# A change to a kernel

A Trainium2 kernel in Tile for eight cores. Each change is traced through the code before it is run; then its result is given, and at the end why.

## The inputs

From the reference program:

~~~python
kernel_name = 'mk_conv_seq_d2_conv_nhwc96_6575f0'
~~~

The reference program's inputs, by name, type and shape, before any split over the cores:

~~~text
x: bfloat16 [4, 128, 96, 96]
L0_conv_g_w: bfloat16 [64, 128]
L0_conv_g_b: bfloat16 [64]
L0_conv_theta_w: bfloat16 [64, 128]
L0_conv_theta_b: bfloat16 [64]
L0_conv_phi_w: bfloat16 [64, 128]
L0_conv_phi_b: bfloat16 [64]
L0_conv_W_w: bfloat16 [128, 64]
L0_conv_W_b: bfloat16 [128]
L0_conv_bn_gamma: bfloat16 [128]
L0_conv_bn_beta: bfloat16 [128]
L0_conv_bn_mean: bfloat16 [128]
L0_conv_bn_var: bfloat16 [128]
L1_conv_g_w: bfloat16 [64, 128]
L1_conv_g_b: bfloat16 [64]
L1_conv_theta_w: bfloat16 [64, 128]
L1_conv_theta_b: bfloat16 [64]
L1_conv_phi_w: bfloat16 [64, 128]
L1_conv_phi_b: bfloat16 [64]
L1_conv_W_w: bfloat16 [128, 64]
L1_conv_W_b: bfloat16 [128]
L1_conv_bn_gamma: bfloat16 [128]
L1_conv_bn_beta: bfloat16 [128]
L1_conv_bn_mean: bfloat16 [128]
L1_conv_bn_var: bfloat16 [128]
~~~

## The kernel

This version passes the check below. Lines that stand in the diff are not repeated here, as marked.

~~~python
import concourse.bass as bass
import concourse.tile as tile
from concourse import mybir
from concourse.libnrt import (
    PhysicalAddress,
    get_dma_mask_from_physical,
    logical_to_physical_core_id,
)
from concourse.masks import make_identity
BF16 = mybir.dt.bfloat16
F32 = mybir.dt.float32
# ... lines 12 to 45 stand in the diff
        xmid = [xs, x2]
        ov = cp.tile([C, 8, HQ], BF16, name="ov")
# ... lines 48 to 203 stand in the diff
                    nid = arm.node_id_4 & 1
                    phys = [logical_to_physical_core_id(base + q, nid, trn_type="TRN2") for q in range(8)]
# ... lines 206 to 328 stand in the diff
~~~

## The check

Each version is built for the chip and then run in the instruction-level simulator with its race detector on. The run must end, and the outputs must be finite and agree with the reference within bounds. A version can fail by a data race, a semaphore race, a deadlock, NaN or inf, wrong values, a read of memory that it has not written, or a refusal by the build. The simulator fills memory that was never written with NaN and refuses most reads of bytes that still belong to an earlier tile. Tile gives a tile its slot at its first write; tiles of one tag take their slots in the order in which the code first writes them, while other ready work may be reordered; a deadlock over slots is found when the kernel is built.

## Change 1, to the kernel above

~~~diff
--- before.py
+++ after.py
@@ -12,34 +12,77 @@
 ALU = mybir.AluOpType
 AX = mybir.AxisListType
 ACTF = mybir.ActivationFunctionType
-PSUM = bass.MemoryType.PSUM
+ENG = mybir.EngineType
 C, CI, H, W = 128, 64, 96, 96
 HQ = 48 * 96
-NCH = 9
-CH = 512
 SHIFT = 32.0
 GW = 66
-PIECES = [(256, [0, 1, 2]), (128, [3, 4]), (256, [5, 6, 7, 8])]
-PIECE_W = [w + len(t) * GW for w, t in PIECES]
-PAIR_COL = {"a": (0, 0), "bc": (0, 128), "de": (1, 0), "fg": (2, 0), "hi": (2, 128)}
-PAIR_TILES = {"a": (0, 0), "bc": (1, 2), "de": (3, 4), "fg": (5, 6), "hi": (7, 8)}
-ORDER = [("bc", 0), ("de", 0), ("fg", 0), ("hi", 0), ("a", 2), ("bc", 1), ("de", 1), ("fg", 1), ("hi", 1)]
-ORDER1 = [("bc", 0), ("de", 0), ("bc", 1), ("a", 2), ("de", 1), ("fg", 0), ("hi", 0), ("fg", 1), ("hi", 1)]
+PIECES = [[0, 1, 2], [3, 4], [5, 6, 7, 8]]
+PIECE_OF = {t: k for k, ts in enumerate(PIECES) for t in ts}
+PIECE_W = [len(t) * (128 + GW) for t in PIECES]
+HALF = [0, 0, 1, 0, 1, 0, 1, 0, 1]
+CHUNKS = [[(512 * c, 512) for c in range(9)], [(512 * c, 512) for c in range(8)] + [(4096, 256), (4352, 256)]]
 def input_shard_spec():
     return {}
+def half_of(side, t):
+    return 1 if (side == 1 and t == 0) else HALF[t]
+def make_groups():
+    seq = []
+    def add(l, ch, side, tiles):
+        seq.extend([(l, ch, side, t)] for t in tiles)
+    a_pair = lambda l, ch: seq.extend([[(l, ch, 0, 0)], [(l, ch, 1, 0)]])
+    L = 0
+    for pr in ((1, 2), (3, 4), (5, 6), (7, 8)):
+        for ch in (0, 1):
+            add(L, ch, 0, pr)
+    for ch in (0, 1):
+        a_pair(L, ch)
+    for pr in ((1, 2), (3, 4), (5, 6), (7, 8)):
+        for ch in (0, 1):
+            add(L, ch, 1, pr)
+    for ch in range(2, 9):
+        add(L, ch, 0, range(1, 9))
+        a_pair(L, ch)
+        add(L, ch, 1, range(1, 9))
+    L = 1
+    for ch in (0, 1):
+        add(L, ch, 0, range(1, 5))
+        a_pair(L, ch)
+        add(L, ch, 1, range(1, 5))
+    for ch in (0, 1):
+        add(L, ch, 0, range(5, 9))
+    for ch in (0, 1):
+        add(L, ch, 1, range(5, 9))
+    for ch in range(2, 8):
+        add(L, ch, 0, range(1, 9))
+        a_pair(L, ch)
+        add(L, ch, 1, range(1, 9))
+    groups = [seq[0:1]]
+    i, n = 1, 3
+    while i < len(seq):
+        groups.append(seq[i:i + n])
+        i += n
+        n = 5 - n
+    for ch in (8, 9):
+        lo = [(L, ch, 0, t) for t in (0, 1, 3, 5, 7)] + [(L, ch, 1, t) for t in (1, 3, 5, 7)]
+        hi = [(L, ch, 1, t) for t in (0, 2, 4, 6, 8)] + [(L, ch, 0, t) for t in (2, 4, 6, 8)]
+        bl = [lo[j:j + 2] for j in range(0, 9, 2)]
+        bh = [hi[j:j + 2] for j in range(0, 9, 2)]
+        banks = [b for p in zip(bl, bh) for b in p]
+        groups += [banks[0:3], banks[3:5], banks[5:8], banks[8:10]]
+    return groups
 def kernel(tc, ins, outs):
     nc = tc.nc
     out = outs[0]
     x_in = ins["x"]
-    pid = nc.sync.partition_id()
-    groups = [list(range(8))]
+    all8 = [list(range(8))]
     with (
         tc.sbuf_pool(name="const", bufs=1) as cp,
         tc.sbuf_pool(name="work", bufs=2) as wp,
-        tc.sbuf_pool(name="pp", bufs=4) as pp,
-        tc.psum_pool(name="ps_s", bufs=2) as ps_s,
+        tc.sbuf_pool(name="pp", bufs=7) as pp,
+        tc.psum_pool(name="ps_s", bufs=1) as ps_s,
         tc.psum_pool(name="ps_acc", bufs=1) as ps_acc,
-        tc.psum_pool(name="ps_m", bufs=2) as ps_m,
+        tc.psum_pool(name="ps_m", bufs=1) as ps_m,
     ):
         xs = cp.tile([C, HQ], BF16, name="xs")
         x2 = cp.tile([C, HQ], BF16, name="x2")
@@ -48,156 +91,181 @@
         th = [cp.tile([128, HQ], BF16, name=f"th{l}") for l in range(2)]
         own = [[cp.tile([128, PIECE_W[k]], BF16, name=f"own{l}_{k}") for k in range(3)] for l in range(2)]
         rcv = [[cp.tile([128, PIECE_W[k]], BF16, name=f"rcv{l}_{k}") for k in range(3)] for l in range(2)]
-        phc = [[[cp.tile([128, PIECES[k][0]], BF16, name=f"phc{l}_{s}_{k}") for k in range(3)] for s in range(2)] for l in range(2)]
-        rcps = cp.tile([128, 2, NCH, 4], F32, name="rcps")
+        rca = [cp.tile([128, 128], BF16, name=f"rca{l}") for l in range(2)]
+        phc = [[[cp.tile([128, len(PIECES[k]) * 128], BF16, name=f"phc{l}_{s}_{k}") for k in range(3)] for s in range(2)] for l in range(2)]
+        rcps = cp.tile([128, 2, 10, 4], F32, name="rcps")
         negc = cp.tile([128, 1], F32, name="negc")
+        warm = cp.tile([128, 1], F32, name="warm")
         ident = cp.tile([128, 128], BF16, name="ident")
-        nc.vector.memset(negc[:], -SHIFT)
-        nc.gpsimd.memset(ov[:, 1:8, :].rearrange("p a b -> p (a b)").bitcast(F32), 0.0)
-        warm = cp.tile([128, 1], F32, name="warm")
-        epst = cp.tile([128, 1], F32, name="epst")
-        nc.vector.memset(epst[:], 1e-5)
-        b_idx = pid // 2
-        h_idx = pid % 2
-        for k in range(3):
-            src = x_in[bass.ds(b_idx, 1), :, bass.ds(h_idx * 48 + 16 * k, 16), :].rearrange("b c h w -> c (b h w)")
-            nc.sync.dma_start(out=xs[:, k * 1536:(k + 1) * 1536], in_=src)
-        make_identity(nc, ident[:])
+        dupid = cp.tile([64, 2, 64], BF16, name="dupid")
+        mhalf = cp.tile([128, 2], F32, name="mhalf")
+        veps = cp.tile([128, 2], F32, name="veps")
+        rstd = cp.tile([128, 2], F32, name="rstd")
+        mean = [cp.tile([128, 1], F32, name=f"mean{l}") for l in range(2)]
         prm = []
         for l in range(2):
+            prm.append({
+                "tp": cp.tile([128, 128], BF16, name=f"tp{l}"),
+                "gw": cp.tile([64, 128], BF16, name=f"gw{l}"),
+                "tb": cp.tile([128, 1], BF16, name=f"tb{l}"),
+                "ww": cp.tile([128, 64], BF16, name=f"ww{l}"),
+                "gb": cp.tile([64, 1], BF16, name=f"gb{l}"),
+                "bn": cp.tile([128, 5], BF16, name=f"bn{l}"),
+                "wt": cp.tile([128, 320], BF16, name=f"wt{l}"),
+                "tbf": cp.tile([128, 1], F32, name=f"tbf{l}"),
+                "inv": cp.tile([128, 1], F32, name=f"inv{l}"),
+                "wsc": cp.tile([128, 64], BF16, name=f"wsc{l}"),
+                "wT": cp.tile([64, 128], BF16, name=f"wT{l}"),
+                "dlt": cp.tile([128, 1], F32, name=f"dlt{l}"),
+                "beff": cp.tile([128, 1], F32, name=f"beff{l}"),
+            })
+        def wload(eng, l):
             g = lambda n: ins[f"L{l}_conv_{n}"][:]
-            d = {}
-            eng = nc.scalar if l == 0 else nc.gpsimd
-            d["tp"] = cp.tile([128, 128], BF16, name=f"tp{l}")
-            eng.dma_start(out=d["tp"][0:64, :], in_=g("theta_w"))
-            eng.dma_start(out=d["tp"][64:128, :], in_=g("phi_w"))
-            d["gw"] = cp.tile([64, 128], BF16, name=f"gw{l}")
-            eng.dma_start(out=d["gw"][:], in_=g("g_w"))
-            d["tb"] = cp.tile([128, 1], BF16, name=f"tb{l}")
-            eng.dma_start(out=d["tb"][0:64, :], in_=g("theta_b")[:, None])
-            eng.dma_start(out=d["tb"][64:128, :], in_=g("theta_b")[:, None])
-            d["ww"] = cp.tile([128, 64], BF16, name=f"ww{l}")
-            nc.gpsimd.dma_start(out=d["ww"][:], in_=g("W_w"))
-            d["gb"] = cp.tile([64, 1], BF16, name=f"gb{l}")
-            nc.gpsimd.dma_start(out=d["gb"][:], in_=g("g_b")[:, None])
-            d["bn"] = cp.tile([128, 5], BF16, name=f"bn{l}")
+            eng.dma_start(out=prm[l]["tp"][0:64, :], in_=g("theta_w"))
+            eng.dma_start(out=prm[l]["tp"][64:128, :], in_=g("phi_w"))
+            eng.dma_start(out=prm[l]["gw"][:], in_=g("g_w"))
+        def bload(eng, l):
+            g = lambda n: ins[f"L{l}_conv_{n}"][:]
+            for h in range(2):
+                eng.dma_start(out=prm[l]["tb"][h * 64:(h + 1) * 64, :], in_=g("theta_b")[:, None])
+        def eload(eng, l):
+            g = lambda n: ins[f"L{l}_conv_{n}"][:]
+            eng.dma_start(out=prm[l]["ww"][:], in_=g("W_w"))
+            eng.dma_start(out=prm[l]["gb"][:], in_=g("g_b")[:, None])
             for j, nm in enumerate(["W_b", "bn_gamma", "bn_beta", "bn_mean", "bn_var"]):
-                nc.gpsimd.dma_start(out=d["bn"][:, j:j + 1], in_=g(nm)[:, None])
-            prm.append(d)
+                eng.dma_start(out=prm[l]["bn"][:, j:j + 1], in_=g(nm)[:, None])
+        make_identity(nc, ident[:])
+        wload(nc.scalar, 0)
+        with tc.manual_schedule(engines={ENG.SP}):
+            for k in range(3):
+                for arm in tc.SwitchCoreId([ENG.SP], n=128):
+                    r = arm.logical % 8
+                    src = x_in[r // 2, :, (r % 2) * 48 + 16 * k:(r % 2) * 48 + 16 * k + 16, :].rearrange("c h w -> c (h w)")
+                    nc.sync.dma_start(out=xs[:, k * 1536:(k + 1) * 1536], in_=src)
+                if k == 0:
+                    bload(nc.sync, 0)
+            eload(nc.sync, 0)
+            wload(nc.sync, 1)
+            bload(nc.sync, 1)
+            eload(nc.sync, 1)
+        nc.vector.memset(negc[:], -SHIFT)
+        nc.vector.memset(rcps[:], 1.0)
         for l in range(2):
             for k in range(3):
-                nc.gpsimd.memset(own[l][k][:, PIECES[k][0]:], 1.0)
-        wts = []
+                nc.gpsimd.memset(own[l][k][:, len(PIECES[k]) * 128:], 1.0)
+        nc.gpsimd.memset(mhalf[:], -0.5)
+        def m_tile(shape, dt, name):
+            return ps_m.tile(shape, dt, name=name, tag="m")
         def prep_weights(l):
             d = prm[l]
-            r = {}
-            pt = ps_m.tile([128, 128], BF16, name="pt", tag="m")
-            nc.tensor.transpose(pt[:], d["tp"][:], ident[:])
-            r["thT"] = cp.tile([128, 2, 64], BF16, name=f"thT{l}")
-            r["pg"] = [cp.tile([128, 128], BF16, name=f"pg{l}_{hh}") for hh in range(2)]
-            for hh in range(2):
-                nc.vector.tensor_copy(r["pg"][hh][:, hh * 64:hh * 64 + 64], pt[:, 64:128])
-            for j in range(2):
-                nc.vector.tensor_copy(r["thT"][:, j, :], pt[:, 0:64])
-            pg = ps_m.tile([128, 64], BF16, name="pg", tag="m")
-            nc.tensor.transpose(pg[:], d["gw"][:], ident[0:64, 0:64])
-            for hh in range(2):
-                nc.vector.tensor_copy(r["pg"][hh][:, 64 - hh * 64:128 - hh * 64], pg[:])
-            r["tbf"] = cp.tile([128, 1], F32, name=f"tbf{l}")
-            nc.vector.tensor_copy(r["tbf"][:], d["tb"][:])
-            wts.append(r)
+            pt = m_tile([128, 192], BF16, "pt")
+            nc.tensor.transpose(pt[:, 0:128], d["tp"][:], ident[:])
+            nc.tensor.transpose(pt[:, 128:192], d["gw"][:], ident[0:64, 0:64])
+            nc.vector.tensor_copy(d["wt"][:, 0:128], pt[:, 64:192])
+            nc.vector.tensor_copy(d["wt"][:, 192:256], pt[:, 0:64])
+            nc.vector.tensor_copy(d["wt"][:, 256:320], pt[:, 0:64])
+            nc.vector.tensor_copy(d["wt"][:, 128:192], pt[:, 64:128])
+            nc.vector.tensor_copy(d["tbf"][:], d["tb"][:])
+        def prep_rstd():
+            for l in range(2):
+                nc.vector.tensor_scalar(out=veps[:, l:l + 1], in0=prm[l]["bn"][:, 4:5], scalar1=1e-5, scalar2=None, op0=ALU.add)
+            nc.gpsimd.tensor_tensor(out=rstd[:], in0=veps[:], in1=mhalf[:], op=ALU.pow)
         def prep_bn(l):
-            d, r = prm[l], wts[l]
+            d = prm[l]
             bn = d["bn"]
-            sq = cp.tile([128, 1], F32, name=f"sq{l}")
-            nc.scalar.activation(sq[:], bn[:, 4:5], ACTF.Sqrt, bias=epst[:], scale=1.0)
-            inv = cp.tile([128, 1], F32, name=f"inv{l}")
-            nc.vector.reciprocal(inv[:], sq[:])
-            nc.vector.tensor_mul(inv[:], inv[:], bn[:, 1:2])
-            wsc = cp.tile([128, 64], BF16, name=f"wsc{l}")
-            nc.vector.tensor_scalar(out=wsc[:], in0=d["ww"][:], scalar1=inv[:, 0:1], scalar2=None, op0=ALU.mult)
-            pw = ps_m.tile([64, 128], BF16, name="pw", tag="m")
-            nc.tensor.transpose(pw[:], wsc[:], ident[:])
-            r["wT"] = cp.tile([64, 128], BF16, name=f"wT{l}")
-            nc.vector.tensor_copy(r["wT"][:], pw[:])
-            pb = ps_m.tile([128, 1], F32, name="pb", tag="m")
-            nc.tensor.matmul(pb[:], lhsT=r["wT"][:], rhs=d["gb"][:], start=True, stop=True)
-            dlt = cp.tile([128, 1], F32, name=f"dlt{l}")
-            nc.vector.tensor_sub(dlt[:], bn[:, 0:1], bn[:, 3:4])
-            beff = cp.tile([128, 1], F32, name=f"beff{l}")
-            nc.vector.scalar_tensor_tensor(out=beff[:], in0=dlt[:], scalar=inv[:, 0:1], in1=bn[:, 2:3], op0=ALU.mult, op1=ALU.add)
-            nc.vector.tensor_add(beff[:], beff[:], pb[:])
-            r["beff"] = beff
+            nc.vector.tensor_mul(d["inv"][:], rstd[:, l:l + 1], bn[:, 1:2])
+            nc.vector.tensor_scalar(out=d["wsc"][:], in0=d["ww"][:], scalar1=d["inv"][:, 0:1], scalar2=None, op0=ALU.mult)
+            nc.vector.tensor_sub(d["dlt"][:], bn[:, 0:1], bn[:, 3:4])
+            nc.vector.scalar_tensor_tensor(out=d["beff"][:], in0=d["dlt"][:], scalar=d["inv"][:, 0:1], in1=bn[:, 2:3], op0=ALU.mult, op1=ALU.add)
+            pw = m_tile([64, 128], BF16, "pw")
+            nc.tensor.transpose(pw[:], d["wsc"][:], ident[:])
+            nc.vector.tensor_copy(d["wT"][:], pw[:])
+        def prep_bn2(l):
+            d = prm[l]
+            pb = m_tile([128, 1], F32, "pb")
+            nc.tensor.matmul(pb[:], lhsT=d["wT"][:], rhs=d["gb"][:], start=True, stop=True)
+            nc.vector.tensor_add(d["beff"][:], d["beff"][:], pb[:])
+        def theta_mm(l, ch, ps):
+            nc.tensor.matmul(ps, lhsT=prm[l]["wt"][:, 192:320], rhs=xmid[l][:, ch * 512:(ch + 1) * 512], start=True, stop=True)
         def theta(l, ch):
-            pth = ps_m.tile([128, CH], F32, name="pth", tag="m")
-            nc.tensor.matmul(pth[:], lhsT=wts[l]["thT"][:].rearrange("p a b -> p (a b)"), rhs=xmid[l][:, ch * CH:(ch + 1) * CH], start=True, stop=True)
-            nc.vector.tensor_scalar(out=th[l][:, ch * CH:(ch + 1) * CH], in0=pth[:], scalar1=wts[l]["tbf"][:, 0:1], scalar2=None, op0=ALU.add)
-        def xtile(l, t):
+            pth = m_tile([128, 512], F32, "pth")
+            theta_mm(l, ch, pth[:])
+            nc.vector.tensor_scalar(out=th[l][:, ch * 512:(ch + 1) * 512], in0=pth[:], scalar1=prm[l]["tbf"][:, 0:1], scalar2=None, op0=ALU.add)
+        def pcol(t):
+            k = PIECE_OF[t]
+            return k, PIECES[k].index(t)
+        def conv(l, t, ps):
             rb, cg = divmod(t, 3)
-            return xmid[l][:].rearrange("c (h w) -> c h w", w=W)[:, rb * 16:(rb + 1) * 16, cg * 32:(cg + 1) * 32]
-        mean = [None, None]
-        def kv(l, k):
-            pairs = [p for p in ("a", "bc", "de", "fg", "hi") if PAIR_COL[p][0] == k]
-            gts = []
-            for pair in pairs:
-                t0, t1 = PAIR_TILES[pair]
-                col = PAIR_COL[pair][1]
-                for hh, t in enumerate((t0, t1)):
-                    pph = ps_m.tile([128, CH], F32, name="pph", tag="m")
-                    nc.tensor.matmul(pph[:], lhsT=wts[l]["pg"][hh][:], rhs=xtile(l, t), start=True, stop=True)
-                    tmp = wp.tile([128, 128], BF16, name="tmp", tag="tmp", bufs=6)
-                    nc.vector.tensor_reduce(
-                        out=tmp[:].rearrange("p (r j) -> p r j", j=16),
-                        in_=pph[:].rearrange("p (r a j b) -> p r j a b", a=2, b=2, j=16),
-                        axis=AX.XY, op=ALU.max)
-                    hs = slice(hh * 64, hh * 64 + 64)
-                    gs = slice(64 - hh * 64, 128 - hh * 64)
-                    nc.vector.tensor_copy(own[l][k][hs, col:col + 128], tmp[hs, :])
-                    if not (pair == "a" and hh == 1):
-                        gts.append((t, tmp, gs))
-                if pair == "a":
-                    m = cp.tile([128, 1], F32, name=f"mean{l}")
-                    nc.vector.tensor_reduce(out=m[:], in_=own[l][k][:, col:col + 128], axis=AX.X, op=ALU.add)
-                    nc.vector.tensor_scalar(out=m[:], in0=m[:], scalar1=1.0 / 128, scalar2=None, op0=ALU.mult)
-                    mean[l] = m
-                nc.vector.tensor_scalar(out=phc[l][0][k][:, col:col + 128], in0=own[l][k][:, col:col + 128], scalar1=mean[l][:, 0:1], scalar2=None, op0=ALU.subtract)
-            nt = len(PIECES[k][1])
-            pgt = ps_m.tile([128, nt, 64], F32, name="pgt", tag="m")
-            for t, tmp, gs in gts:
-                nc.tensor.matmul(pgt[:, PIECES[k][1].index(t), :], lhsT=tmp[:], rhs=ident[:, gs], start=True, stop=True)
-            off = PIECES[k][0]
+            xt = xmid[l][:].rearrange("c (h w) -> c h w", w=W)[:, rb * 16:(rb + 1) * 16, cg * 32:(cg + 1) * 32]
+            nc.tensor.matmul(ps, lhsT=prm[l]["wt"][:, HALF[t] * 64:HALF[t] * 64 + 128], rhs=xt, start=True, stop=True)
+            k, j = pcol(t)
+            nc.vector.tensor_reduce(
+                out=own[l][k][:, j * 128:(j + 1) * 128].rearrange("p (r j) -> p r j", j=16),
+                in_=ps.rearrange("p (r a j b) -> p r j a b", a=2, b=2, j=16),
+                axis=AX.XY, op=ALU.max)
+            if t == 0:
+                mb = cp.tile([64, 1], F32, name=f"mb{l}")
+                mbb = cp.tile([64, 1], BF16, name=f"mbb{l}")
+                nc.vector.tensor_reduce(out=mb[:], in_=own[l][0][0:64, 0:128], axis=AX.X, op=ALU.add)
+                nc.vector.tensor_copy(mbb[:], mb[:])
+                return mbb
+        def mean_dup(l, mbb):
+            pm = m_tile([128, 1], F32, "pm")
+            nc.tensor.matmul(pm[:], lhsT=dupid[:].rearrange("p a b -> p (a b)"), rhs=mbb[:], start=True, stop=True)
+            nc.vector.tensor_copy(mean[l][:], pm[:])
+        def center(l, t0, t1):
+            k, j0 = pcol(t0)
+            _, j1 = pcol(t1)
+            sl = slice(j0 * 128, (j1 + 1) * 128)
+            nc.vector.tensor_scalar(out=phc[l][0][k][:, sl], in0=own[l][k][:, sl], scalar1=mean[l][:, 0:1], scalar2=None, op0=ALU.subtract)
+        def g_transpose(l, k):
+            nt = len(PIECES[k])
+            pgt = m_tile([128, nt, 64], F32, "pgt")
+            for j, t in enumerate(PIECES[k]):
+                gs = slice(64 - HALF[t] * 64, 128 - HALF[t] * 64)
+                nc.tensor.matmul(pgt[:, j, :], lhsT=own[l][k][:, j * 128:(j + 1) * 128], rhs=ident[:, gs], start=True, stop=True)
+            off = nt * 128
             gv = own[l][k][:, off:off + nt * GW].rearrange("p (n e) -> p n e", e=GW)
             nc.vector.tensor_copy(gv[:, :, 0:64], pgt[:])
         def gsl(l, side, t):
-            k = next(k for k in range(3) if t in PIECES[k][1])
-            off = PIECES[k][0] + PIECES[k][1].index(t) * GW
-            src = own if side == 0 else rcv
-            return src[l][k][:, off:off + 65]
-        def phl(l, side, pair, half):
-            k, col = PAIR_COL[pair]
-            return phc[l][side][k][half * 64:(half + 1) * 64, col:col + 128]
-        def step_tiles(l, st):
-            pair, side = st
-            if side == 2:
-                return [(0, 0), (1, 0)], [phl(l, 0, "a", 0), phl(l, 1, "a", 1)]
-            return [(side, t) for t in PAIR_TILES[pair]], [phl(l, side, pair, 0), phl(l, side, pair, 1)]
-        cc = tc.collective(replica_groups=groups, shared_outs=[r[:] for rr in rcv for r in rr] + [ov[:]], sems=15)
-        with cc as cc:
+            k, j = pcol(t)
+            off = len(PIECES[k]) * 128 + j * GW
+            return (own if side == 0 else rcv)[l][k][:, off:off + 65]
+        def phl(l, side, t):
+            k, j = pcol(t)
+            h = half_of(side, t)
+            return phc[l][side][k][h * 64:(h + 1) * 64, j * 128:(j + 1) * 128]
+        shared = [r[:] for rr in rcv for r in rr] + [r[:] for r in rca] + [ov[:]]
+        with tc.collective(replica_groups=all8, shared_outs=shared, sems=16) as cc:
+            def pair_mask(ps):
+                return get_dma_mask_from_physical(ps, ps ^ 1)
+            pair_bits = bin(get_dma_mask_from_physical(0, 1)).count("1")
             def exchange(l, k):
                 sem = cc.sems[l * 3 + k]
-                for arm in tc.SwitchCoreId([mybir.EngineType.Pool], n=128):
+                for arm in tc.SwitchCoreId([ENG.Pool], n=128):
                     ps = arm.pa.phys
                     pa = PhysicalAddress.from_phys(ps ^ 1)
-                    cc.remote_dma(rcv[l][k][:], own[l][k][:], remote_sem=sem, pid=pa.pnc, routing_id=pa.rid,
-                                  dma_engine_mask=get_dma_mask_from_physical(ps, ps ^ 1))
-                cc.wait_inc(sem, bin(get_dma_mask_from_physical(0, 1)).count("1"), acquire=[rcv[l][k][:]])
-            def center_rcv(l, k):
-                w = PIECES[k][0]
-                nc.vector.tensor_scalar(out=phc[l][1][k][:], in0=rcv[l][k][:, 0:w], scalar1=mean[l][:, 0:1], scalar2=None, op0=ALU.subtract)
+                    kw = dict(remote_sem=sem, pid=pa.pnc, routing_id=pa.rid, dma_engine_mask=pair_mask(ps))
+                    cc.remote_dma(rcv[l][k][:], own[l][k][:], **kw)
+                    if k == 0:
+                        cc.remote_dma(rca[l][64:128, :], own[l][0][0:64, 0:128], **kw)
+            def receive(l, k):
+                sem = cc.sems[l * 3 + k]
+                acq = [rcv[l][k][:]] + ([rca[l][64:128, :]] if k == 0 else [])
+                cc.wait_inc(sem, pair_bits * len(acq), acquire=acq)
+                nt = len(PIECES[k])
+                m = mean[l]
+                if k == 0:
+                    nc.vector.tensor_scalar(out=phc[l][1][0][64:128, 0:128], in0=rca[l][64:128, :], scalar1=m[64:128, 0:1], scalar2=None, op0=ALU.subtract)
+                c0 = 128 if k == 0 else 0
+                nc.vector.tensor_scalar(out=phc[l][1][k][:, c0:nt * 128], in0=rcv[l][k][:, c0:nt * 128], scalar1=m[:, 0:1], scalar2=None, op0=ALU.subtract)
             def send_out(ch):
                 sem = cc.sems[6 + ch]
-                sl = slice(ch * CH, (ch + 1) * CH)
-                for arm in tc.SwitchCoreId([mybir.EngineType.Pool], n=256):
+                q0, qn = CHUNKS[1][ch]
+                sl = slice(q0, q0 + qn)
+                dst = out.rearrange("b c (t h) w -> c b t (h w)", t=2)
+                src = ov[:].rearrange("p (b t) q -> p b t q", t=2)
+                for arm in tc.SwitchCoreId([ENG.Pool, ENG.SP], n=256):
                     lg = arm.logical
                     base = lg - lg % 8
                     r = lg % 8
@@ -206,123 +274,228 @@
                     if r == 0:
                         tot = sum(bin(get_dma_mask_from_physical(phys[q], phys[0])).count("1") for q in range(1, 8))
                         cc.wait_inc(sem, tot, acquire=[ov[:, 1:8, sl]])
+                        for t in range(2):
+                            nc.sync.dma_start(out=dst[:, :, t, sl], in_=src[:, :, t, sl])
                     else:
                         pa = PhysicalAddress.from_phys(phys[0])
                         cc.remote_dma(ov[:, r, sl], ov[:, 0, sl], remote_sem=sem, pid=pa.pnc, routing_id=pa.rid,
                                       dma_engine_mask=get_dma_mask_from_physical(phys[r], phys[0]))
-                dst = out.rearrange("b c (t h) w -> c b t (h w)", t=2)
-                src = ov[:].rearrange("p (b t) q -> p b t q", t=2)
-                for t in range(2):
-                    nc.sync.dma_start(out=dst[:, :, t, sl], in_=src[:, :, t, sl])
-            state = {}
+            groups = make_groups()
+            n = len(groups)
+            s_ps, p_sb = {}, {}
+            received = set()
+            total = {}
+            for g in groups:
+                for b in g:
+                    for v in b:
+                        total[v[:2]] = total.get(v[:2], 0) + 1
+            def ensure(i):
+                if i >= n:
+                    return
+                for b in groups[i]:
+                    for (l, ch, side, t) in b:
+                        key = (l, PIECE_OF[t])
+                        if side == 1 and key not in received:
+                            received.add(key)
+                            receive(*key)
+            def width(g):
+                return len(g[0]) * CHUNKS[g[0][0][0]][g[0][0][1]][1]
             def qk(i):
-                l, ch, st = steps[i]
-                _, ph = step_tiles(l, st)
-                s = ps_s.tile([128, 2, CH], F32, name="s", tag="s")
-                state[i] = s
-                for hh in range(2):
-                    nc.tensor.matmul(s[:, hh, :], lhsT=ph[hh], rhs=th[l][hh * 64:(hh + 1) * 64, ch * CH:(ch + 1) * CH], start=True, stop=True)
+                g = groups[i]
+                nb = 2 if i % 2 == 0 else 3
+                s = ps_s.tile([128, nb, 512], F32, name=f"s{nb}", tag=f"s{nb}")
+                s_ps[i] = s
+                cols = max(len(b) for b in g)
+                for c in range(cols):
+                    for j, b in enumerate(g):
+                        if c >= len(b):
+                            continue
+                        l, ch, side, t = b[c]
+                        q0, qn = CHUNKS[l][ch]
+                        h = half_of(side, t)
+                        nc.tensor.matmul(s[:, j, c * qn:(c + 1) * qn], lhsT=phl(l, side, t),
+                                         rhs=th[l][h * 64:(h + 1) * 64, q0:q0 + qn], start=True, stop=True)
+            pvq = []
             def ex(i):
-                p = pp.tile([128, 2, CH], BF16, name="p", tag="p")
-                nc.scalar.activation(p[:], state[i][:], ACTF.Exp, bias=negc[:], scale=1.0)
-                state[i] = p
-            accs = {}
-            def pv(i):
-                l, ch, st = steps[i]
-                k = i % 9
-                if k == 0:
-                    accs[(l, ch)] = [ps_acc.tile([128, 4, 65], F32, name=f"acc{h}", tag=f"acc{h}") for h in range(2)]
-                acc = accs[(l, ch)]
-                tiles, _ = step_tiles(l, st)
-                p = state.pop(i)
-                for jj in range(2):
-                    side, t = tiles[jj]
-                    g1 = gsl(l, side, t)
-                    for qt in range(4):
-                        for h in range(2):
-                            nc.tensor.matmul(acc[h][:, qt, :], lhsT=p[h * 64:(h + 1) * 64, jj, qt * 128:(qt + 1) * 128],
-                                             rhs=g1[h * 64:(h + 1) * 64, :],
-                                             start=(k == 0 and jj == 0 and qt == 0), stop=(k == 8 and jj == 1),
-                                             skip_group_check=True)
-            ys = {}
+                g = groups[i]
+                nb = 2 if i % 2 == 0 else 3
+                w = width(g)
+                p = pp.tile([128, nb, 512], BF16, name=f"p{nb}", tag=f"p{nb}")
+                nc.scalar.activation(p[:, 0:len(g), 0:w], s_ps.pop(i)[:, 0:len(g), 0:w], ACTF.Exp, bias=negc[:], scale=1.0)
+                for j, b in enumerate(g):
+                    for c, v in enumerate(b):
+                        pvq.append((v, p, j, c))
+            accs, done, ys = {}, {}, {}
+            tasks = []
+            def pv(entry):
+                (l, ch, side, t), p, j, c = entry
+                q0, qn = CHUNKS[l][ch]
+                key = (l, ch)
+                if key not in accs:
+                    accs[key] = [ps_acc.tile([128, 4, 65], F32, name=f"acc{h}", tag=f"acc{h}") for h in range(2)]
+                    done[key] = 0
+                acc = accs[key]
+                k = done[key]
+                done[key] += 1
+                g1 = gsl(l, side, t)
+                for qt in range(qn // 128):
+                    for h in range(2):
+                        nc.tensor.matmul(acc[h][:, qt, :], lhsT=p[h * 64:(h + 1) * 64, j, c * qn + qt * 128:c * qn + (qt + 1) * 128],
+                                         rhs=g1[h * 64:(h + 1) * 64, :],
+                                         start=(k == 0 and qt == 0), stop=(done[key] == total[key]),
+                                         skip_group_check=True)
+                return done[key] == total[key]
             def norm(l, ch):
-                a0, a1 = accs.pop((l, ch))
+                a0, a1 = accs[(l, ch)]
+                nq = CHUNKS[l][ch][1] // 128
                 t0 = wp.tile([128, 4, 65], F32, name="t0", tag="t0")
-                nc.vector.tensor_copy(t0[:], a0[:])
-                nc.vector.tensor_add(t0[:], t0[:], a1[:])
-                r = rcps[:, l, ch, :]
-                nc.vector.reciprocal(r, t0[:, :, 64])
+                nc.vector.tensor_copy(t0[:, 0:nq, :], a0[:, 0:nq, :])
+                nc.vector.tensor_add(t0[:, 0:nq, :], t0[:, 0:nq, :], a1[:, 0:nq, :])
+                r = rcps[:, l, ch, 0:nq]
+                nc.vector.reciprocal(r, t0[:, 0:nq, 64])
                 y = wp.tile([128, 4, 64], BF16, name="y", tag="y")
-                nc.vector.tensor_mul(y[:], t0[:, :, 0:64], r.unsqueeze(2).to_broadcast([128, 4, 64]))
+                nc.vector.tensor_mul(y[:, 0:nq, :], t0[:, 0:nq, 0:64], r.unsqueeze(2).to_broadcast([128, nq, 64]))
                 ys[(l, ch)] = y
             def transp(l, ch):
                 y = ys[(l, ch)]
-                pt = ps_m.tile([64, 4, 128], BF16, name="pty", tag="m")
-                for qt in range(4):
+                nq = CHUNKS[l][ch][1] // 128
+                pt = m_tile([64, 4, 128], BF16, "pty")
+                for qt in range(nq):
                     nc.tensor.transpose(pt[:, qt, :], y[:, qt, :], ident[:])
-                yt = wp.tile([64, CH], BF16, name="yt", tag="yt")
-                nc.vector.tensor_copy(yt[:], pt[:].rearrange("p a b -> p (a b)"))
+                yt = wp.tile([64, 512], BF16, name="yt", tag="yt")
+                nc.vector.tensor_copy(yt[:, 0:nq * 128], pt[:, 0:nq, :].rearrange("p a b -> p (a b)"))
                 ys[(l, ch)] = yt
             def wconv(l, ch):
                 yt = ys.pop((l, ch))
-                po = ps_m.tile([128, CH], F32, name="po", tag="m")
-                nc.tensor.matmul(po[:], lhsT=wts[l]["wT"][:], rhs=yt[:], start=True, stop=True)
-                sl = slice(ch * CH, (ch + 1) * CH)
+                q0, qn = CHUNKS[l][ch]
+                po = m_tile([128, 512], F32, "po")
+                nc.tensor.matmul(po[:, 0:qn], lhsT=prm[l]["wT"][:], rhs=yt[:, 0:qn], start=True, stop=True)
+                sl = slice(q0, q0 + qn)
                 dst = x2[:, sl] if l == 0 else ov[:, 0, sl]
-                nc.vector.scalar_tensor_tensor(out=dst, in0=po[:], scalar=wts[l]["beff"][:, 0:1], in1=xmid[l][:, sl], op0=ALU.add, op1=ALU.add)
-            nc.scalar.activation(warm[:], negc[:], ACTF.Exp)
-            prep_weights(0)
-            theta(0, 0)
-            for k in range(3):
-                kv(0, k)
-                exchange(0, k)
-            for k in range(3):
-                center_rcv(0, k)
-            for ch in range(1, 9):
-                theta(0, ch)
-            prep_bn(0)
-            prep_weights(1)
-            prep_bn(1)
-            steps = [(l, ch, st) for l in range(2) for ch in range(NCH) for st in (ORDER if l == 0 else ORDER1)]
-            n = len(steps)
-            def chunk_post(l, ch, slot):
-                if slot == 0:
-                    norm(l, ch)
-                elif slot == 2:
-                    transp(l, ch)
-                elif slot == 3:
-                    wconv(l, ch)
-                    if l == 1:
-                        send_out(ch)
-                elif slot == 4 and l == 0:
-                    theta(1, ch)
-                elif slot == 5 and l == 0 and ch in (2, 5, 8):
-                    k = ch // 3
-                    kv(1, k)
-                    exchange(1, k)
-                    center_rcv(1, k)
-            for i in range(n):
-                slot = i % 9
-                l, ch, _ = steps[i]
-                if i == 0:
-                    qk(0)
-                    qk(1)
-                ex(i)
-                if i + 2 < n:
-                    nl = steps[i + 2]
-                    if not (nl[0] == 1 and l == 0):
+                nc.vector.scalar_tensor_tensor(out=dst, in0=po[:, 0:qn], scalar=prm[l]["beff"][:, 0:1], in1=xmid[l][:, sl], op0=ALU.add, op1=ALU.add)
+                if l == 1:
+                    send_out(ch)
+            mb1 = []
+            def conv_task(t):
+                ps = m_tile([128, 512], F32, "pph")
+                r = conv(1, t, ps[:])
+                if r is not None:
+                    mb1.append(r)
+                if t in (2, 4, 6, 8):
+                    center(1, t - 1 if t > 2 else 0, t)
+            def g_task(k):
+                g_transpose(1, k)
+                exchange(1, k)
+            def finish_chunk(l, ch, i):
+                norm(l, ch)
+                new = [(0, i + 1, lambda: transp(l, ch)), (0, i + 2, lambda: wconv(l, ch))]
+                if l == 0:
+                    if ch == 8:
+                        for t in PIECES[2]:
+                            new.append((1, i + 3, lambda t=t: conv_task(t)))
+                        new.append((1, i + 3, lambda: g_task(2)))
+                        new.append((1, i + 3, lambda: theta(1, ch)))
+                    else:
+                        new.append((1, i + 3, lambda: theta(1, ch)))
+                        if ch == 2:
+                            new.append((1, i + 4, lambda: conv_task(0)))
+                            new.append((1, i + 4, lambda: mean_dup(1, mb1[0])))
+                            new.append((1, i + 4, lambda: conv_task(1)))
+                            new.append((1, i + 4, lambda: conv_task(2)))
+                            new.append((1, i + 4, lambda: g_task(0)))
+                        if ch == 5:
+                            new.append((1, i + 4, lambda: conv_task(3)))
+                            new.append((1, i + 4, lambda: conv_task(4)))
+                            new.append((1, i + 4, lambda: g_task(1)))
+                tasks.extend(new)
+            def run_tasks(i, cap):
+                for _ in range(cap):
+                    best = None
+                    for k, (pr, e, f) in enumerate(tasks):
+                        if e <= i and (best is None or pr < tasks[best][0]):
+                            best = k
+                    if best is None:
+                        return
+                    tasks.pop(best)[2]()
+            with tc.manual_schedule(engines={ENG.PE, ENG.Activation, ENG.DVE}):
+                nc.scalar.activation(warm[:], negc[:], ACTF.Exp)
+                nc.vector.tensor_scalar(out=dupid[:], in0=ident[0:64, 0:64].unsqueeze(1).to_broadcast([64, 2, 64]), scalar1=1.0 / 128, scalar2=None, op0=ALU.mult)
+                prep_weights(0)
+                sa = ps_s.tile([128, 3, 512], F32, name="s3", tag="s3")
+                sb = ps_s.tile([128, 2, 512], F32, name="s2", tag="s2")
+                ka = [ps_acc.tile([128, 512], F32, name=f"ka{h}", tag=f"acc{h}") for h in range(2)]
+                def theta_act(ch, ps):
+                    theta_mm(0, ch, ps)
+                    nc.scalar.activation(th[0][:, ch * 512:(ch + 1) * 512], ps, ACTF.Identity, bias=prm[0]["tbf"][:], scale=1.0)
+                mbb = conv(0, 0, sa[:, 0, :])
+                theta_act(0, sb[:, 0, :])
+                conv(0, 1, sa[:, 1, :])
+                mean_dup(0, mbb)
+                center(0, 0, 1)
+                theta_act(1, sb[:, 1, :])
+                qk(0)
+                conv(0, 2, sa[:, 2, :])
+                center(0, 2, 2)
+                conv(0, 3, ka[0][:])
+                qk(1)
+                conv(0, 4, ka[1][:])
+                center(0, 3, 4)
+                g_transpose(0, 0)
+                exchange(0, 0)
+                def kv_tail(t):
+                    ka = ps_acc.tile([128, 512], F32, name=f"ka{HALF[t]}", tag=f"acc{HALF[t]}")
+                    conv(0, t, ka[:])
+                for i in range(n):
+                    ex(i)
+                    ensure(i + 3)
+                    if i + 2 < n:
                         qk(i + 2)
-                if slot == 1:
-                    pv(i - 1)
-                if slot != 0:
-                    pv(i)
-                prev = (l, ch - 1) if ch > 0 else (l - 1, 8)
-                if prev[0] >= 0 and not (l == 1 and ch == 0):
-                    chunk_post(prev[0], prev[1], slot)
-                if l == 0 and ch == 8 and slot == 8:
-                    for s in range(9):
-                        chunk_post(0, 8, s)
-                    qk(i + 1)
-                    qk(i + 2)
-            for s in range(9):
-                chunk_post(1, 8, s)
+                    if i == 0:
+                        kv_tail(5)
+                        kv_tail(6)
+                        center(0, 5, 6)
+                        g_transpose(0, 1)
+                        exchange(0, 1)
+                    elif i == 1:
+                        kv_tail(7)
+                        kv_tail(8)
+                        center(0, 7, 8)
+                    elif i == 2:
+                        g_transpose(0, 2)
+                        exchange(0, 2)
+                        tasks.append((0, 6, prep_rstd))
+                        tasks.append((0, 8, lambda: prep_bn(0)))
+                        tasks.append((0, 8, lambda: prep_bn2(0)))
+                        for ch in range(2, 9):
+                            tasks.append((1 if ch > 2 else 0, 5, lambda ch=ch: theta(0, ch)))
+                        tasks.append((2, 10, lambda: prep_weights(1)))
+                        tasks.append((2, 12, lambda: prep_bn(1)))
+                        tasks.append((2, 12, lambda: prep_bn2(1)))
+                    if i >= 3:
+                        budget = 5 if i % 2 else 4
+                        fin = False
+                        cur = None
+                        k = 0
+                        while budget and k < len(pvq) and not fin:
+                            v = pvq[k][0]
+                            if cur is None:
+                                open_ = [c for c in accs if done[c] < total[c]]
+                                cur = open_[0] if open_ else v[:2]
+                            if v[:2] != cur:
+                                k += 1
+                                continue
+                            fin = pv(pvq.pop(k))
+                            budget -= 1
+                        if fin:
+                            finish_chunk(cur[0], cur[1], i)
+                        run_tasks(i, 1)
+                i = n
+                while pvq or tasks:
+                    cur = None
+                    while pvq:
+                        v = pvq[0][0]
+                        fin = pv(pvq.pop(0))
+                        if fin:
+                            finish_chunk(v[0], v[1], i)
+                            break
+                    run_tasks(i + 100, 100)
~~~

### Trace

1. The hunks, in order.
   - Constants: `PIECES`, `HALF` and `CHUNKS` are recut. Layer 1's last 512 columns become two chunks of 256. `make_groups` lists score blocks in groups of two or three banks.
   - Pools: `pp` has 7 buffers. `ps_s` has one each of tags `s2` and `s3`, `ps_acc` has `acc0` and `acc1`, and `ps_m` has one `m`.
   - Parameters: tiles `wt`, `tbf`, `wT`, `beff`, `rca`, `dupid`, `mean` and `rstd`. Input loads move to SP under a manual schedule.
   - Preparation: `prep_weights`, `prep_rstd`, `prep_bn`, `prep_bn2`, `conv`, `mean_dup`, `center`, `g_transpose`.
   - Exchange: sends are split from `receive`, with 16 semaphores. `send_out` covers ten layer-1 chunks.
   - Main loop: `pvq` with a budget, plus a `tasks` list with priorities, with PE, Activation and DVE in written order.

2. PSUM space. `s3` takes 3 banks, `s2` takes 2, `acc0` and `acc1` take 2, and `m` takes 1. That makes 8 banks of 2 KiB, the size of PSUM in the Trainium skill (PSUM — Partial Sum Buffer). The largest `m` tile is `[128, 512]` F32, exactly one bank.

3. Do group index and bank count agree? The plain `seq` has 9·18 = 162 entries for layer 0 and 8·18 = 144 for layer 1, 306 in all. Group 0 takes one entry, and the other 305 are 61 runs of 3 then 2, so the groups are 0 to 122. The four groups per tail chunk have 3, 2, 3, 2 banks and begin at 123, which is odd and takes `s3`. In the tail, `[0:3]`, `[3:5]` and `[5:8]` hold two blocks of 256 per bank, and `[8:10]` holds one, so `width` is uniform within each group.

4. Weight columns. `wt[:, 0:128] = pt[:, 64:192]` gives phi, g. Columns 128:192 repeat phi, and 192:320 hold theta twice. `HALF` 0 selects phi, g, and `HALF` 1 selects g, phi. `g_transpose` takes the opposite half through `ident[:, gs]`. These agree.

5. Opening order. `sb` is drained by two `theta_act` calls before `qk(0)` reuses `s2`, and `sa` by three convs before `qk(1)` reuses `s3`. Group 1 needs tiles 1 and 2, and `center(0, 0, 1)` and `center(0, 2, 2)` stand before `qk(1)`. Group 3 (entries 6 to 8) needs tile 5, centred at `i == 0` before `qk(3)` at `i == 1`.

6. Exchange. The first side-1 block is entry 17, in group 7, so `ensure(7)` at i = 4 calls `receive(0, 0)`. All layer-0 sends have been written by i = 2. For k = 0, two sends raise one semaphore and the wait is `pair_bits * len(acq)`, with `len(acq)` = 2. That is the full sum, so neither send can be missing. Semaphores run to 6 + 9 = 15, inside 16.

7. Does `p` run out of slots? Group 2k+1 holds entries 5k+1 to 5k+3; group 2k+2 holds 5k+4 and 5k+5. Chunk 0's last entries are 32 and 33, and 33 = 5·6+3 is in group 13. Chunk 1's entries wait until then, holding `p3` tiles of groups 1, 3, 5, 7, 9, 11 and 13: seven of seven. At i = 14 the budget of 4 takes entries 2, 3, 6 and 7, freeing group 1 before `ex(15)` asks for an eighth. It fits exactly.

8. When does chunk 0 finish? The chunk-0 pv calls are: i = 3 takes 0, 1, 4, 5, 8; i = 4 takes 9; i = 5 takes 12, 13; i = 6 none; i = 7 takes 16, 17; i = 8 takes 20; i = 9 takes 21; i = 10 takes 24, 25; i = 11 takes 28; i = 12 takes 29; i = 13 takes 32, 33. That is 18, equal to `total`. So `finish_chunk(0, 0, 13)` adds `transp` at 14, `wconv` at 15 (both priority 0) and `theta(1, 0)` as `(1, i + 3, ...)`, so eligible at 16.

9. Who writes `prm[1]["wt"]` before `theta(1, 0)` reads it? Only `prep_weights(1)`, queued as `tasks.append((2, 10, lambda: prep_weights(1)))`. `run_tasks(i, 1)` runs one task per trip. It picks the lowest priority number among those with `e <= i`, and the earliest in the list on a tie.
   - i = 3, 4: nothing eligible.
   - i = 5: `theta(0, 2)`, priority 0.
   - i = 6: `prep_rstd`.
   - i = 7: `theta(0, 3)`.
   - i = 8: `prep_bn(0)`.
   - i = 9: `prep_bn2(0)`.
   - i = 10, 11, 12, 13: `theta(0, 4)` to `theta(0, 7)`, priority 1, ahead of the priority-2 preparation.
   - i = 14: `transp(0, 0)`.
   - i = 15: `wconv(0, 0)`.
   - i = 16: `theta(0, 8)`, listed before `theta(1, 0)`.
   - i = 17: `theta(1, 0)`, still priority 1 against 2.

10. Can `prep_weights(1)` slip in earlier? Every trip from 10 to 16 has an eligible task of priority 0 or 1, so no. At i = 17 chunk 1 finishes too (4+5+4+5 = 18), but its tasks begin at 18 and leave the choice unchanged. After it come `transp(0, 1)` at 18, `wconv(0, 1)` at 19 and `theta(1, 1)` at 20. The preparation is first picked at 21.

11. Consequence. `theta(1, 0)` runs `theta_mm`, whose `lhsT=prm[l]["wt"][:, 192:320]` has had no writer for layer 1. Its DVE step also reads `prm[1]["tbf"]`, unwritten. `wload` and `bload` fill only `tp`, `gw` and `tb`. PE and DVE keep written order, so no reordering puts the preparation first, and a dependency tracker has no earlier write to attach.

12. Remaining places. `wT` and `beff` of layer 0 come from i = 8 and 9, before `wconv(0, 0)` at 15. `rca[64:128]` is written remotely and only that half is read; columns 0:128 of `phc[l][1][0]` on partitions 0:64 stay unwritten, but `half_of(1, 0)` is 1, so `phl` never reads them. Whether Pool takes `ALU.pow` the Trainium skill does not say.

13. Weighing. The read of layer 1's `wt` and `tbf` before any write is fixed by the Python trace order and holds on every schedule. Builder refusal of the early read is a lesser possibility, as is a refusal of the Pool power operation. The forecast is a failure by a read of memory never written, at `theta(1, 0)`.

Verdict before the run: it reads memory that it has not written, or goes out of bounds (chance of passing: 4 in 100).

### Result

The version read memory that it had not written, or went out of bounds.

~~~text
concourse.bass_interp.WorkerFailure: Worker process crashed during simulation: 1 (exit code 1), 2 (exit code 1), 5 (exit code 1), 6 (exit code 1)
Worker 1 raised RuntimeError: Attempt to read data for sbuf tensor wt1_172 (id: 66) accessed memory that's uninitialized
(The other workers' errors are in this exception's `raised`, and on stderr.)
~~~

## Trying a fix

Step 9 found it: `wt1_172` is `prm[1]["wt"]`, which `theta(1, 0)` reads while its only writer, `prep_weights(1)`, waits at priority 2. A repair must place the preparation first; priority 0 lets it run at i = 10, before any layer-1 theta or conv task.

~~~diff
--- before.py
+++ after.py
@@ -469,5 +469,5 @@
                         for ch in range(2, 9):
                             tasks.append((1 if ch > 2 else 0, 5, lambda ch=ch: theta(0, ch)))
-                        tasks.append((2, 10, lambda: prep_weights(1)))
+                        tasks.append((0, 10, lambda: prep_weights(1)))
                         tasks.append((2, 12, lambda: prep_bn(1)))
                         tasks.append((2, 12, lambda: prep_bn2(1)))
~~~

At i = 10 no other priority-0 task is eligible, so `wt` and `tbf` of layer 1 are written there, and `theta(1, 0)` follows at 20. `theta(0, 4)` to `theta(0, 8)` end at 17, before `qk(29)` at 27 first needs chunk 4. The layer-1 `prep_bn` pair runs near 33, long before its `wconv`. No space total changes. A hidden fault in the exchange, the output path or the Pool power is the main remaining risk. Chance of passing: 77 in 100.

The patched version passed the check.

The run confirms that the patched version builds and ends with outputs within bounds; it was not run on a chip. The patch cures the fault by a true reordering of the writes before the first read. It gives up little of the change: `theta(0, 7)` moves from i = 13 to 16. `prep_bn(1)` and `prep_bn2(1)` stay at priority 2 and still rest on a free trip before layer 1's `wconv`.

## Why change 1 failed

A tile must have its writer picked before its first reader, and `run_tasks(i, 1)` picks by priority number before list position, so a lower eligibility number does not put the preparation first. The rule comes from the check's refusal of memory never written. Before the change, `prep_weights(1)` was a direct call ahead of the main loop, so no queue could delay it.

A chip would be harmed (not run): columns 0:1024 of `th[1]` would be computed from whatever bytes lay in `wt` and `tbf`.

The trace in hindsight. Steps 9 to 11 decided it, and their trip-by-trip picks recount correctly, as do the 18 chunk-0 entries in step 8 and the seven held `p3` tiles in step 7.

Step 1 is too broad in "Input loads move to SP", which holds for the other parameter loads only: the `xs` loads were already `nc.sync.dma_start`, and layer 0's `tp` and `gw` still go through `wload(nc.scalar, 0)`. The same step's "groups of two or three banks" overlooks group 0, `seq[0:1]`, which fills only one, as step 3 implies. Nothing rests on either.

The result settles step 13's doubt about a builder refusal, since the version was built and simulated. The patched version keeps `op=ALU.pow`, which settles step 12's doubt for the build and simulator only. The unwritten `tbf` of step 11 is not named in the message; the patch writes it in the same call.

To carry over. Where set-up work is moved into a priority queue that runs one task per trip, replay the picks by hand and check that the writer of each tile is picked before its first reader; an earlier eligibility number alone does not ensure it.
